# A change to a kernel

A Trainium2 kernel in raw Bass. Each change is traced through the code before it is run; then its result is given, and at the end why.

## The kernel

This version passes the check below. Parts that the changes do not touch are left out, as marked.

~~~python
from contextlib import ExitStack
import concourse.bass as bass
from concourse import mybir
F32 = mybir.dt.float32
BF16 = mybir.dt.bfloat16
I32 = mybir.dt.int32
ALU = mybir.AluOpType
ACT = mybir.ActivationFunctionType
AX = mybir.AxisListType
P = 128
T = 8192
NT = T // P
NB = 32
E = 8
C = 128
HID = 512
SL = 256
NX0 = 2 * T // SL + E - 1
NX1 = 2 * T // SL
# ... lines 20 to 24 left out
KEPT = 22
NF = 3
MOE_AFTER = 19
SENT_FROM = 6
ROUTED_BY = [6, 7, 8, 9]
NP = NB // 2
MOMENTS = [9, 8, 7, 5, 6, 3, 2, 4, 1, 0]
def view(ap, off, dims):
    return bass.AP(tensor=ap.tensor, offset=ap.offset + off, ap=[list(ap.ap[0])] + [list(d) for d in dims])
# ... lines 34 to 44 left out
def scatter_steps():
    steps, n = {}, 0
    for u in range(53, NU):
        for _ in range((1, 1, 2, 1, 1, 0)[u % 6]):
            if n < 2 * NT and (n != NT or u % 6 == 0):
                steps.setdefault(u, []).append((n % NT, n // NT))
                n += 1
    while n < 2 * NT:
        steps.setdefault(NU, []).append((n % NT, n // NT))
        n += 1
    return steps
def masked_before(u):
    return 4 * (u // 6) + (0, 1, 2, 2, 2, 3)[u % 6]
def pair_of(u):
    if u >= 3 and (u - 3) % 2 == 0 and (u - 3) // 2 < 3 * NB:
        q = (u - 3) // 2
        return q, (0, 1) if q % 3 == 1 else (0, 1, 2, 3)
    if u >= 4 and (u - 4) % 2 == 0 and ((u - 4) // 2) % 3 == 1 and (u - 4) // 2 < 3 * NB:
        return (u - 4) // 2, (2, 3)
# ... lines 64 to 80 stand in the diff
        self.engine, self.sem, self.n = engine, sem, 0
    def mark(self, instruction):
        instruction.then_inc(self.sem, 1)
        self.n += 1
        return self.n
    def wait(self, n=None):
        self.engine.wait_ge(self.sem, self.n if n is None else n)
class Sems:
    pass
class Mem:
    pass
def memory(nc, ctx, a, out):
    m = Mem()
    def sbx(stack, name, shape, dt=F32):
        return stack.enter_context(nc.sbuf_tensor("s_" + name, shape, dt))
# ... lines 96 to 99 left out
    m.PS = [ps[:, 512 * k:512 * k + 512] for k in range(8)]
    m.PA = ps[:, 0:1024]
    m.PB = [ps[:, 1024 + 1024 * k:2048 + 1024 * k] for k in range(2)]
    m.xd0 = nc.dram_tensor("xd0", (NX0 * SL, ROW), F32, kind="Internal").ap()
    m.xd1 = nc.dram_tensor("xd1", (NX1 * SL + 2 * T, ROW), F32, kind="Internal").ap()
    m.yd0 = nc.dram_tensor("yd0", (NX0 * SL + 2 * T, C), F32, kind="Internal").ap()
    m.yd1 = nc.dram_tensor("yd1", (NX1 * SL + 2 * T, C), F32, kind="Internal").ap()
    m.yr0, m.yr1 = m.yd0[NX0 * SL:, :], m.yd1[NX1 * SL:, :]
    m.yk0, m.yk1 = (y.rearrange("(k i p) c -> k p i c", p=P, k=2) for y in (m.yr0, m.yr1))
    m.x1d = nc.dram_tensor("x1d", (T, C), F32, kind="Internal").ap().rearrange("(i p) c -> p i c", p=P)
# ... lines 110 to 112 left out
    m.XN = m.XNp[:, :, 0:C]
    m.place = m.XNp[:, :, C]
    m.to = [sb(f"to{k}", [P, 2], I32) for k in range(8)]
    m.XTp = sb("XT", [P, T + 16])
    m.XT = m.XTp[:, 8:8 + T]
    m.RS = sb("RS", [P, T])
    m.ident = sb("ident", [P, P])
# ... lines 120 to 139 left out
    m.mk = [small[:, 154 + j:155 + j] for j in range(4)]
# ... lines 141 to 157 left out
    at = ExitStack()
    m.SC = sbx(at, "SC", [P, NT, E])
    m.upb = sbx(at, "upb", [P, E, 4])
    m.big = sbx(at, "big", [P, E, 72])
    m.r0 = routing(at, "r0")
    m.r0.sc = m.SC
    m.zero = sbx(at, "zero", [P, 16 * ROW])
    m.cs = sbx(at, "cs", [P, 512])
    m.W0 = sbx(at, "W0", [P, 9, P])
    m.RT = [sbx(at, f"RT{k}", [P, 512]) for k in range(2)]
    m.RQ = [sbx(at, f"RQ{k}", [P, 256]) for k in range(2)]
    m.KK = [sbx(at, f"KK{k}", [P, 2, 256]) for k in range(2)]
    m.QM = [sbx(at, f"QM{k}", [P, 2, 4, 256]) for k in range(2)]
    m.S1 = [sbx(at, f"S1{k}", [P, 1024]) for k in range(3)]
    m.PP = [sbx(at, f"PP{k}", [P, 1024]) for k in range(4)]
    m.VM = [sbx(at, f"VM{k}", [P, 2, 16, 32]) for k in range(2)]
    at.close()
    es = ExitStack()
    m.DBt = [sbx(es, f"DBt{k}", [P, C]) for k in range(5)]
    x = m.x0 = Mem()
    x.n, x.base, x.NWB, x.NXB = NX0, 0, 5, 6
    x.W = [sbx(es, f"W0_{k}", [P, 2, 512]) for k in range(5)]
    x.X = [sbx(es, f"X0_{k}", [P, 2, ROW]) for k in range(6)]
    x.XG = [sbx(es, f"XG0_{k}", [P, SL]) for k in range(2)]
    x.HH = [sbx(es, f"HH0_{k}", [P, 4, SL]) for k in range(2)]
    x.Y = [sbx(es, f"Y0_{k}", [P, 2, C]) for k in range(4)]
    x.xr = m.xd0[0:NX0 * SL, :].rearrange("(i t p) c -> i p t c", p=P, t=2)
# ... lines 185 to 187 left out
    m.swd = sbx(es, "swd", [P, 4, C])
    m.sbu = sbx(es, "sbu", [P, 4])
    m.sbd = sbx(es, "sbd", [P, C])
    m.WO = sbx(es, "WO", [P, C])
    m.YG = [sbx(es, f"YG{k}", [P, 4, 2, C]) for k in range(3)]
    m.U = [sbx(es, f"U{k}", [P, 4, C]) for k in range(2)]
    m.EX = [sbx(es, f"EX{k}", [P, 4, C]) for k in range(2)]
    m.XB = [sbx(es, f"XB{k}", [P, 4, C]) for k in range(5)]
# ... lines 196 to 198 left out
    taken = [0]
# ... lines 200 to 207 left out
    m.W1 = from_rs([3, P])
    m.OW = from_rs([P])
    m.OB = from_rs([C])
    m.MQ = from_rs([2, P], BF16)
    m.AUG = from_rs([16, P], BF16)
    m.MVt = [from_rs([256], BF16) for k in range(2)]
    m.rs_constants = taken[0]
    m.MM = [from_rs([2, 16]) for k in range(2)]
    m.MR = from_rs([2, 16])
    m.MS = [from_rs([2, P], BF16) for k in range(2)]
# ... lines 218 to 235 stand in the diff
    m.YC = sbx(bt, "YC", [P, 256])
    r.O = sbx(bt, "r1O", [P, 2, NT, E])
    r.O2 = r.O[:].rearrange("p k i e -> p (k i) e")
    r.pos, r.sf = sbx(bt, "r1pos", [P, 2 * NT]), sbx(bt, "r1sf", [P, 2 * NT])
    r.base, r.cnt = sbx(bt, "r1base", [P, 4, E]), sbx(bt, "r1cnt", [P, E])
    m.small1 = sbx(bt, "small1", [P, 2 * NT])
    m.mx = sbx(bt, "mx", [P, NT])
    r.SA, r.TS = (m.SS[:, 20 + 8 * k:28 + 8 * k, :].rearrange("p a (i e) -> p (a i) e", e=E) for k in range(2))
    r.row = r.SA[0:33, 0:NT, :].rearrange("p i e -> p (i e)")
    r.sc = m.LG
    x = m.x1 = Mem()
    x.n, x.base, x.NWB, x.NXB = NX1, NX0, 2, 6
    x.W = [sbx(bt, f"W1_{k}", [P, 2, 512]) for k in range(2)]
    x.X = [sbx(bt, f"X1_{k}", [P, 2, ROW]) for k in range(6)]
    m.b1s, m.b2s = sbx(bt, "b1s", [P, E, 4]), sbx(bt, "b2s", [P, E, C])
    bt.close()
# ... lines 252 to 264 left out
    x.XG = [carve([SL]) for k in range(2)]
    x.HH = [carve([4, SL]) for k in range(2)]
    x.Y = [carve([2, C]) for k in range(4)]
    x.xr = m.xd1[0:NX1 * SL, :].rearrange("(i t p) c -> i p t c", p=P, t=2)
    x.yd = m.yd1
    carve = carver()
    m.ZG = [carve([8 * C]).rearrange("p (c k n) -> p c k n", c=4, k=2) for k in range(NF)]
    m.ZU = [carve([4, C]) for k in range(NF)]
    m.ZE = [carve([4, C]) for k in range(NF)]
    m.ZX = [carve([4, C]) for k in range(NF)]
    return m
def semaphores(nc, ctx):
# ... lines 277 to 281 left out
    s.zero_y, s.placed, s.to, s.nb, s.norm_a, s.cnt_row = (sem(n) for n in (
        "l_zero_y", "placed", "to", "nb", "norm_a", "cnt_row"))
# ... lines 284 to 292 left out
    s.turn, s.xg, s.eup, s.eact, s.edown, s.y = (sem(n) for n in ("turn", "xg", "eup", "eact", "edown", "y"))
    s.W = [[sem(f"l_W{n}_{k}") for k in range((5, 2)[n])] for n in range(2)]
    s.X = [[sem(f"l_X{n}_{k}") for k in range(6)] for n in range(2)]
# ... lines 296 to 302 left out
    s.zw, s.zv, s.xw, s.qp, s.kp, s.vp, s.qs, s.ks, s.vn, s.q4, s.k4 = (sem(n) for n in (
        "zw", "zv", "xw", "qp", "kp", "vp", "qs", "ks", "vn", "q4", "k4"))
    s.scl_a, s.scl, s.max, s.maxv, s.neg, s.mturn, s.mvt = (sem(n) for n in (
        "scl_a", "scl", "max", "maxv", "neg", "mturn", "mvt"))
    s.sc, s.ex, s.wv, s.rec, s.yn, s.o1, s.given = (sem(n) for n in ("sc", "ex", "wv", "rec", "yn", "o1", "given"))
    s.zg = [sem(f"l_zg{k}") for k in range(NF)]
    s.zx = [sem(f"l_zx{k}") for k in range(NF)]
    s.out = [sem(f"l_out{k}") for k in range(NF)]
    s.fcomb, s.ftanh, s.taken, s.fex, s.fx = (sem(n) for n in ("fcomb", "ftanh", "taken", "fex", "fx"))
# ... lines 312 to 326 left out
def expert_rows(e, m, s, x, n):
    X, Y = s.X[n], s.Y[n]
    def load(i):
        k = i - x.NXB
        if k >= 0:
            e.wait_ge(s.turn, x.base + k + 1)
            e.wait_ge(s.to, x.base + k + 1)
        e.dma_start(x.X[i % x.NXB][:], x.xr[i]).then_inc(X[i % x.NXB], 16)
# ... lines 335 to 366 left out
def load_last(e, m, s, p):
    z = p % NF
    if p >= NF:
        e.wait_ge(s.fcomb, p - NF + 1)
    for k in range(2):
        e.dma_start(m.ZG[z][:, :, k, :], m.yk1[k][:, 4 * p:4 * p + 4, :]).then_inc(s.zg[z], 16)
    if p >= NF:
        e.wait_ge(s.out[z], 16 * (p // NF))
    e.dma_start(m.ZX[z], m.x1d[:, 4 * p:4 * p + 4, :]).then_inc(s.zx[z], 16)
def second_constants(e, m, s):
    a = m.a
    e.wait_ge(s.oproj, -(-m.rs_constants // 512))
    for d, src in ((m.W1, a["w1a"].rearrange("c (m n) -> c m n", m=3)), (m.OW, a["o_w"]),
# ... lines 380 to 383 left out
        e.dma_start(d, src).then_inc(s.c1, 16)
# ... lines 385 to 394 left out
def sync_program(e, m, s):
# ... lines 396 to 403 left out
    for d, filled in ((m.xd0, s.zero), (m.xd1[0:NX1 * SL, :], s.zero), (m.yr1, s.zero_y)):
# ... lines 405 to 440 left out
    for p in range(NF):
        load_last(e, m, s, p)
    for p in range(NP):
        e.wait_ge(s.fx, p + 1)
        e.dma_start(m.ov[:, 4 * p:4 * p + 4, :], m.ZX[p % NF]).then_inc(s.out[p % NF], 16)
        if p + NF < NP:
            load_last(e, m, s, p + NF)
    for k in range(NF):
        e.wait_ge(s.out[k], 16 * len(range(k, NP, NF)))
def scatter_rows(e, m, xd, sem, i, k):
    e.indirect_dma_start(out=xd, out_offset=bass.IndirectOffsetOnAxis(ap=m.slots[:, k, i:i + 1], axis=0),
                         in_=m.XNp[:, i, 0:C + 1], in_offset=None).then_inc(sem, 16)
def places(e, m, s, x, choice, upto):
    e.tensor_scalar(m.place, m.row[:, 0:NT], float(x.n * SL + choice * T), None, ALU.add).then_inc(s.placed, 1)
    e.wait_ge(s.placed, upto)
def expert_results(e, m, s, x, n):
    for i in range(x.n):
        to = m.to[i % 8]
# ... lines 459 to 463 left out
def query_sum(e, m, s, b, x):
    q, rt = 2 * b + x // 2, m.RT[0]
    e.wait_ge(s.rt, 4 * b + x + 1)
    if q >= 2:
        e.wait_ge(s.qm, q - 1)
    e.tensor_tensor(m.RQ[q % 2][:], rt[:, 0:256], rt[:, 256:512], ALU.add).then_inc(s.rq, 1)
def causal(e, m, s, u):
    sel = m.S1[u % 3][:].rearrange("p (b q) -> p b q", q=P)
    e.wait_ge(s.ev1, u + 1)
# ... lines 473 to 485 stand in the diff
        e.wait_ge(s.wv, 2 * t)
    elif n in (1, 2, 5, 6):
        e.wait_ge(s.sc, 4 * t + {1: 1, 2: 2, 5: 3, 6: 4}[n])
    elif n == 3:
        e.wait_ge(s.kp, min(t + 3, NB))
    elif n == 4:
        e.wait_ge(s.wv, 2 * t + 1)
    elif n == 7:
# ... lines 494 to 496 left out
def gpsimd_program(e, m, s):
    half = m.pw[:, 0:1]
    e.memset(m.XTp[:, 0:8], 0.0)
    e.memset(m.XTp[:, T + 8:T + 16], 0.0).then_inc(s.zvm, 1)
# ... lines 501 to 530 left out
    for g in range(NG + 3):
# ... lines 532 to 535 left out
        if g == NG - 7:
# ... lines 537 to 539 left out
            e.memset(view(m.ON[:], 0, [[40, 4], [1, 8]]), 1.0).then_inc(s.zv, 1)
        if g == NG - 5:
            e.memset(m.VN[1][:], 0.0).then_inc(s.zv, 1)
        if g == NG - 3:
            for x in (m.XW[0][:], m.XW[1][:], m.XW[2][:], m.MS[0], m.MS[1]):
# ... lines 545 to 551 left out
    for t in range(NB):
        rows = scatters.get(t, [])
        at = sorted(MOMENTS[10 - len(rows):])
        for n in range(10):
            if n == 4 and t + 3 < NB:
                windows(e, m, s, t + 3)
            slot_moment(e, s, t, n)
            if n in at:
                i, k = rows[at.index(n)]
                e.wait_ge(s.slots, 2)
                if (i, k) == (0, 1):
                    e.wait_ge(s.scat1, 16 * NT)
                    places(e, m, s, m.x1, 1, 4)
                scatter_rows(e, m, m.xd1, s.scat1, i, k)
# ... lines 566 to 571 stand in the diff
def query_masks(e, m, s, b, kind, js):
    q = 2 * b + kind
    e.wait_ge(s.rq, q + 1)
    if b >= 2:
        e.wait_ge((s.sc1, s.sc2)[kind], 6 * (b - 1))
    for j in js:
        i = e.mul(m.QM[b % 2][:, kind, j, :], m.RQ[q % 2][:], m.mk[j])
        if j == 3:
            i.then_inc(s.qm, 1)
def value_copy(e, m, s, b):
    dst = view(m.VM[b % 2][:], 0, [[128, 8], [40, 4], [1, 8]])
    src = m.PS[7][:, 0:256].rearrange("p (g h d) -> p g h d", g=8, h=4)
# ... lines 584 to 587 left out
    e.copy(dst, src).then_inc(s.vm, 1)
def first_scores_copy(e, m, s, u):
# ... lines 590 to 592 left out
    e.mul(m.S1[u % 3][:], m.PA, 1.0 / 64.0).then_inc(s.ev1, 1)
def queries_copy(e, m, s, b):
# ... lines 595 to 598 left out
    e.copy(m.QS[b % 3][:], m.PS[7 if b >= 3 else 0][:, 0:256]).then_inc(s.qs, 1)
def queries_apart(e, m, s, b, js):
    e.wait_ge(s.qs, b + 1)
    if b >= 2:
        e.wait_ge(s.sc, 4 * (b - 1))
    for j in js:
        i = e.mul(m.Q4[b % 2][:, j, :], m.QS[b % 3][:], m.mk[j])
        if j == 3:
            i.then_inc(s.q4, 1)
def keys_copy(e, m, s, b):
    e.wait_ge(s.kp, b + 1)
# ... lines 610 to 622 stand in the diff
    src = m.PS[7 if b else 2].rearrange("p (g h d) -> p g h d", g=16, h=4)
    e.wait_ge(s.vp, b + 1)
    e.wait_ge(s.zv, 4)
    if b >= 2:
        e.wait_ge(s.wv, 2 * (b - 1))
    e.copy(dst, src).then_inc(s.vn, 1)
def maximum_copy(e, m, s, b):
    e.wait_ge(s.mturn, b + 1)
    e.wait_ge(s.qp, min(b + 3, NB))
    if b >= 2:
        e.wait_ge(s.sc, 4 * (b - 1))
    e.copy(m.MVt[b % 2][64:128, :], m.PS[7][64:128, 256:384].bitcast(BF16)).then_inc(s.mvt, 1)
def exponents(e, m, s, b, hp):
    n = 2 * b + hp
    for half in range(2):
# ... lines 638 to 640 left out
        e.activation(m.PX[hp][:, 2 * half:2 * half + 2, :].rearrange("p r n -> p (r n)"),
                     m.ps[:, (2 + 2 * half) * 512:(4 + 2 * half) * 512], ACT.Exp, scale=m.scl[:, 0:1]).then_inc(s.ex, 1)
def expert_act(e, m, s, x, n, func, bias):
# ... lines 644 to 647 left out
    for i in range(x.n):
        for j in range(4):
# ... lines 650 to 652 left out
            e.activation(x.HH[i % 2][:, j, :], m.PS[j][:, 0:SL], func, bias=bias(i, j)).then_inc(s.eact, 1)
# ... lines 654 to 661 left out
def end_act(e, m, s, g, k):
    if k == 0:
# ... lines 664 to 666 left out
        for c in range(4):
            i = e.activation(m.EX[g % 2][:, c, :], m.U[g % 2][:, c, :], ACT.Tanh, scale=m.am[g % 2][:, 4 + c:5 + c])
        i.then_inc(s.tanh, 1)
    if k == 1:
        e.wait_ge(s.xpose, 17 + g)
        e.copy(m.XT[:, g * 512:g * 512 + 512], m.PS[7][:]).then_inc(s.xt, 1)
    if k == 2:
        e.wait_ge(s.lg1, g + 1)
        e.copy(m.LG[:, 4 * g:4 * g + 4, :].rearrange("p c n -> p (c n)"), m.PS[7][:, 0:4 * E]).then_inc(s.lg_sb, 1)
def scalar_program(e, m, s):
    a = m.a
    for dst, src in ((m.ident[:], a["c_ident"]), (m.small[:], a["c_small"]), (m.wgA[:, 0, :], a["g0"]),
                     (m.wgA[:, 1, :], a["g1"]), (m.bias8[:], a["bias"].partition_broadcast(P)),
                     (m.scl[:], a["us"].partition_broadcast(P))):
        e.dma_start(dst, src).then_inc(s.const, 16)
    e.wait_ge(s.const, 96)
    e.copy(m.identb[:], m.ident[:])
    e.dma_start(m.upb[:], a["up_b"].rearrange("e (p j) -> p e j", j=4)).then_inc(s.upb, 16)
    route_consts(e, m, s, m.r0)
    for k in range(9):
        if k < 8:
            e.wait_ge(s.nb, k + 1)
            for i in range(8 * k, 8 * k + 5):
                ins = e.activation(m.XN[:, i, :], m.XN[:, i, :], ACT.Identity, bias=m.nb[:, i:i + 1], scale=m.rstd[:, i:i + 1])
            ins.then_inc(s.norm_a, 1)
# ... lines 692 to 694 left out
        for g in (2 * k - 2, 2 * k - 1):
            if k >= 1:
                e.wait_ge(s.xpose, g + 1)
                e.copy(m.XT[:, g * 512:g * 512 + 512], m.PS[g % 2][:]).then_inc(s.xt, 1)
    query_masks(e, m, s, 0, 1, range(4))
    for u in range(-1, NU + 4):
# ... lines 701 to 706 left out
        if u < 0:
            e.wait_ge(s.gate, 1)
            e.activation(m.SC[:], m.SC[:], ACT.Exp, scale=-1.0).then_inc(s.gate_exp, 1)
            continue
# ... lines 711 to 715 left out
        if v == 2 and b >= 1:
            e.wait_ge(s.pv, 3 * b)
            e.copy(m.RS[:, (b - 1) * 256:b * 256], m.PS[6][:, 0:256]).then_inc(s.yt, 1)
# ... lines 719 to 721 left out
    for g in range(NG):
# ... lines 723 to 726 left out
        if g == NG - 2:
            e.activation(m.scl[:, 1:2], m.scl[:, 0:1], ACT.Exp, scale=-1.0).then_inc(s.scl_a, 1)
# ... lines 729 to 752 left out
    for t in range(NB + 1):
# ... lines 754 to 759 left out
            exponents(e, m, s, t, 0)
        if t < 2:
            end_act(e, m, s, NG - 2 + t, 2)
        if t + 2 < NB:
            keys_copy(e, m, s, t + 2)
            keys_apart(e, m, s, t + 2)
        if t + 1 < NB:
            value_pad(e, m, s, t + 1)
        for p in pairs_combined(t):
# ... lines 769 to 775 stand in the diff
            exponents(e, m, s, t, 1)
        if t + 1 < NB:
            queries_apart(e, m, s, t + 1, (2, 3))
            maximum_copy(e, m, s, t + 1)
        if t + 3 < NB:
            queries_copy(e, m, s, t + 3)
        if t == MOE_AFTER:
            expert_act(e, m, s, m.x1, 1, ACT.Relu, lambda i, j: m.b1s[:, i // 8, j:j + 1])
def route_dve(e, m, s, o, r, layer):
# ... lines 785 to 791 left out
    for k in range(2):
        o.wait()
        o.mark(e.tensor_reduce(mm[:, k, :], cur, AX.X, ALU.max))
# ... lines 795 to 799 left out
        o.mark(e.tensor_tensor(c1, c1, k3, ALU.mult))
        yield
        o.wait()
        o.mark(e.tensor_reduce(rr, c1, AX.X, ALU.max))
        yield
        o.wait()
        if k == 0:
# ... lines 807 to 809 left out
            o.mark(e.scalar_tensor_tensor(s2, O[:, 0, :, :], -4.0, cur, ALU.mult, ALU.add))
# ... lines 811 to 815 left out
    o.mark(e.tensor_tensor(rr, mm[:, 0, :], mm[:, 1, :], ALU.add))
    if layer == 0:
        o.wait()
        o.mark(e.tensor_scalar(rr, rr, 1e-6, None, ALU.add))
# ... lines 820 to 822 left out
    o.mark(e.tensor_tensor(m.wgt[:], mm, bcast(rr, 1, 2), ALU.mult))
# ... lines 824 to 830 left out
    e.tensor_tensor(SA, bcast(r.low[:], 2, E), bcast(r.cnt[:], 1, 2 * NT), ALU.mult).then_inc(s.rank, 1)
    yield
    ex, inc, cnt = TS, SA, base[:, 3, :]
    if layer == 0:
# ... lines 835 to 841 left out
        o.mark(e.tensor_reduce(base[:, 0, :], b64, AX.X, ALU.add))
# ... lines 843 to 845 left out
        for q in range(1, E):
            o.wait()
            o.mark(e.tensor_tensor(base[:, 1, q:q + 1], base[:, 1, q:q + 1], base[:, 1, q - 1:q], ALU.add))
# ... lines 849 to 851 left out
        o.mark(e.tensor_scalar(base[:, 2, :], base[:, 2, :], float(SL), None, ALU.mult))
        yield
    o.wait()
    for k in range(2):
        half = ex[:, k * NT:(k + 1) * NT, :]
        e.wait_ge(s.low, 2 * layer + k + 1)
        e.tensor_tensor(half, r.O[:, k, :, :], bank[:].rearrange("p (i e) -> p i e", e=E), ALU.mult).then_inc(s.low_used, 1)
        yield
    e.wait_ge(s.low_used, 2 * layer + 2)
    o.mark(e.tensor_reduce(pos[:], ex, AX.X, ALU.add))
# ... lines 862 to 864 left out
    o.mark(e.tensor_tensor(ex, O2, bcast(bs, 1, 2 * NT), ALU.mult))
    yield
    o.wait()
    o.mark(e.tensor_reduce(sf[:], ex, AX.X, ALU.add))
# ... lines 869 to 872 left out
    if layer == 0:
        o.mark(e.tensor_tensor(sf[:], sf[:], pos[:], ALU.add))
        o.wait()
        e.tensor_copy(fl, sf[:]).then_inc(s.slots, 1)
        yield
        return
    vgh = inc.rearrange("p i e -> p (i e)")
    v, g, h = (vgh[:, 2 * NT * q:2 * NT * (q + 1)] for q in range(3))
    o.mark(e.tensor_scalar(v, pos[:], float(CAP), None, ALU.is_lt))
    e.tensor_scalar(g, pos[:], float(CAP - 1), None, ALU.min)
    e.drain()
# ... lines 884 to 890 stand in the diff
    o.wait()
    o.mark(e.tensor_tensor(h, h, g, ALU.subtract))
    yield
    o.mark(e.tensor_scalar(pos[:], v, -1.0, 1.0, ALU.mult, ALU.add))
    o.wait()
    o.mark(e.tensor_tensor(h, h, pos[:], ALU.mult))
    o.wait()
    o.mark(e.tensor_tensor(h, h, g, ALU.add))
# ... lines 899 to 901 left out
def gate_first(e, m, s, o):
# ... lines 903 to 905 left out
    e.tensor_tensor(sc[:], m.PS[6][:].rearrange("p (i e) -> p i e", e=E), bcast(m.bias8[:], 1, NT), ALU.add).then_inc(s.gate, 1)
    yield
    e.wait_ge(s.gate_exp, 1)
    o.mark(e.tensor_scalar(sc[:], sc[:], 1.0, None, ALU.add))
# ... lines 910 to 918 left out
    o.mark(e.tensor_reduce(eid, m.big[:].rearrange("p e i -> p i e"), AX.X, ALU.add))
# ... lines 920 to 923 left out
    o.mark(e.tensor_scalar(ixf, eid, float(P), m.pcol, ALU.mult, ALU.add))
# ... lines 925 to 932 left out
    for q in range(E):
        o.mark(e.tensor_scalar(oh, eid, float(q), None, ALU.is_equal))
        o.wait()
        o.mark(e.tensor_tensor(ub2, bcast(oh, 2, 4), bcast(m.upb[:, q, :], 1, 72), ALU.mult))
        o.wait()
        if q < E - 1:
            o.mark(e.tensor_tensor(UB, UB, ub2, ALU.add))
        else:
            e.tensor_tensor(UB, UB, ub2, ALU.add).then_inc(s.ub, 1)
        yield
def gate_second(e, m, s, o):
    mx, sc = m.mx, m.LG
    e.wait_ge(s.lg_sb, NG)
    o.mark(e.tensor_reduce(mx[:], sc[:], AX.X, ALU.max))
# ... lines 947 to 951 left out
    o.mark(e.tensor_reduce(mx[:], sc[:], AX.X, ALU.add))
# ... lines 953 to 955 left out
    o.mark(e.tensor_tensor(sc[:], sc[:], bcast(mx[:], 2, E), ALU.mult))
    yield
    yield from route_dve(e, m, s, o, m.r1, 1)
def statistics(e, m, s, o, i0, n, src, w6, tmp):
    done = [o.mark(e.bn_stats(w6[:, k, :], src[:, k, :])) for k in range(n)]
# ... lines 961 to 965 left out
    e.tensor_scalar(tmp[:, 0:n], m.mv[:, i0:i0 + n, 1], 1e-5, None, ALU.add).then_inc(s.var, 1)
def normalise(e, m, s, i0, n, src):
    for k in range(n):
        i = e.tensor_scalar(m.XN[:, i0 + k, :], src[:, k, :], m.mv[:, i0 + k, 0:1], m.rstd[:, i0 + k:i0 + k + 1],
                            ALU.subtract, ALU.mult)
    i.then_inc(s.norm, 1)
def rotate(e, m, s, b, x):
# ... lines 973 to 977 left out
    e.tensor_tensor(rt[:], m.PS[7], m.cs[:], ALU.mult).then_inc(s.rt, 1)
    if x % 2 == 1:
# ... lines 980 to 982 left out
        e.tensor_tensor(m.KK[b % 2][:, x // 2, :], rt[:, 0:256], rt[:, 256:512], ALU.add).then_inc(s.ka, 1)
def end_dve(e, m, s, o, g, k):
    U, YG, X, am = m.U[g % 2], m.YG[g % 3], m.XB[g % 5], m.am[g % 2]
    if k == 0:
# ... lines 987 to 989 left out
        for c in range(4):
            o.mark(e.scalar_tensor_tensor(U[:, c, :], YG[:, c, 0, :], m.wgt[:, 0, 4 * g + c:4 * g + c + 1],
                                          shared[:, c * P:(c + 1) * P], ALU.mult, ALU.add))
        for c in range(4):
            o.wait(o.n - 3 + c)
            i = e.scalar_tensor_tensor(U[:, c, :], YG[:, c, 1, :], m.wgt[:, 1, 4 * g + c:4 * g + c + 1], U[:, c, :],
                                       ALU.mult, ALU.add)
        i.then_inc(s.comb, 1)
        e.wait_ge(s.comb, g + 1)
        o.mark(e.tensor_tensor(U[:], U[:], bcast(m.sbd[:], 1, 4), ALU.add))
        o.wait()
        o.mark(e.tensor_reduce(am[:, 0:4], U[:], AX.X, ALU.max, apply_absolute_value=True))
        o.wait()
        o.mark(e.tensor_scalar(am[:, 4:8], am[:, 0:4], 0.1, 1e-6, ALU.mult, ALU.add))
# ... lines 1004 to 1006 left out
        e.tensor_scalar(am[:, 4:8], am[:, 0:4], 0.05, None, ALU.mult).then_inc(s.u, 1)
    if k == 1:
        e.wait_ge(s.tanh, g + 1)
        o.mark(e.scalar_tensor_tensor(U[:], m.EX[g % 2][:], 1.0, U[:], ALU.add, ALU.mult))
        o.wait()
        e.wait_ge(s.oproj, g + 1)
        for c in range(4):
            i = e.scalar_tensor_tensor(U[:, c, :], m.PS[projected(g)][:, c * P:(c + 1) * P], am[:, 4 + c:5 + c], U[:, c, :],
                                       ALU.mult, ALU.mult)
# ... lines 1016 to 1018 left out
        e.tensor_tensor(X[:], U[:], X[:], ALU.add).then_inc(s.x1, 1)
# ... lines 1020 to 1022 left out
        statistics(e, m, s, o, 4 * g, 4, X, m.w6[g % 2], m.tmp[g % 4])
    if k == 2:
        e.wait_ge(s.rstd, 9 + g)
        normalise(e, m, s, 4 * g, 4, X)
def maxima_dve(e, m, s, b, hf):
    n = 2 * b + hf
    for rp in (1, 0):
        e.wait_ge(s.max, 2 * n + 2 - rp)
        if b >= 2 and hf == 0 and rp == 1:
            e.wait_ge(s.neg, b - 1)
        e.tensor_reduce(m.MM[b % 2][:, hf, 8 * rp:8 * rp + 8],
                        m.ps[:, 1024 * rp:1024 * rp + 1024].rearrange("p (x n) -> p x n", x=8), AX.X, ALU.max).then_inc(s.maxv, 1)
# ... lines 1035 to 1047 left out
def divide_second(e, m, s, b):
    e.wait_ge(s.wv, 2 * b + 2)
    e.reciprocal(m.RC[:], m.PS[6][:, 256:512]).then_inc(s.rec, 1)
    e.wait_ge(s.rec, b + 1)
    if b >= 1:
        e.wait_ge(s.o1, b)
    e.tensor_tensor(m.YC[:], m.PS[6][:, 0:256], m.RC[:], ALU.mult).then_inc(s.yn, 1)
def keep_second(e, m, s, b):
    at = 2 * (b % KEPT)
    e.wait_ge(s.o1, b + 1)
    if b >= KEPT:
        e.wait_ge(s.taken, (b - KEPT) // 2 + 1)
    e.tensor_tensor(m.SS[:, at:at + 2, :], m.PS[6][:, 0:256].rearrange("p (c n) -> p c n", c=2), bcast(m.OB, 1, 2),
                    ALU.add).then_inc(s.given, 1)
def combine_last(e, m, s, o, p):
    z = p % NF
    U, ZG = m.ZU[z], m.ZG[z]
    e.wait_ge(s.zg[z], 32 * (p // NF + 1))
    if p >= NF:
        e.wait_ge(s.fx, p - NF + 1)
    for c in range(4):
        o.mark(e.tensor_scalar(U[:, c, :], ZG[:, c, 0, :], m.wgt[:, 0, 4 * p + c:4 * p + c + 1], None, ALU.mult))
    for c in range(4):
        o.wait(o.n - 3 + c)
        i = e.scalar_tensor_tensor(U[:, c, :], ZG[:, c, 1, :], m.wgt[:, 1, 4 * p + c:4 * p + c + 1], U[:, c, :],
# ... lines 1073 to 1089 stand in the diff
    def turned(i):
# ... lines 1091 to 1097 stand in the diff
        e.tensor_tensor(m.to[i % 8][:], x.X[i % x.NXB][:, :, C], m.row[:, 2 * i:2 * i + 2], ALU.max).then_inc(s.to, 1)
    def result(i):
        e.wait_ge(s.edown, x.base + i + 1)
        if n == 0:
            e.wait_ge(s.W[0][i % x.NWB], 48 * (i // x.NWB + 1))
        if i >= 4:
            e.wait_ge(s.Y[n][i % 4], 32 * (i // 4))
# ... lines 1105 to 1115 stand in the diff
    e.memset(m.pw[:], -0.5)
    def norm_statistics(k):
        e.wait_ge(s.x[k], 16)
        if k >= 2:
            e.wait_ge(s.rstd, k - 1)
        statistics(e, m, s, o, 8 * k, 8, m.XN[:, 8 * k:8 * k + 8, :], m.w6[k % 2], m.tmp[k % 2])
    norm_statistics(0)
    for k in range(8):
        if k < 7:
            norm_statistics(k + 1)
        e.wait_ge(s.rstd, k + 1)
        e.scalar_tensor_tensor(m.nb[:, 8 * k:8 * k + 8], m.mv[:, 8 * k:8 * k + 8, 0], -1.0, m.rstd[:, 8 * k:8 * k + 8],
                               ALU.mult, ALU.mult).then_inc(s.nb, 1)
# ... lines 1129 to 1136 left out
    for u in range(-1, NU + 4):
        v, b = u % 6, u // 6
        if 0 <= u < NU:
# ... lines 1140 to 1146 left out
            e.tensor_tensor(m.PP[u % 4][:], m.PB[u % 2], m.S1[u % 3][:], ALU.mult).then_inc(s.prod, 1)
# ... lines 1148 to 1156 left out
    for g in range(NG):
# ... lines 1158 to 1160 left out
        if g == NG - 1:
            maxima_dve(e, m, s, 0, 0)
        if g >= 1:
            end_dve(e, m, s, o, g - 1, 1)
    end_dve(e, m, s, o, NG - 3, 2)
    maxima_dve(e, m, s, 0, 1)
    split_max(e, m, s, o, 0)
    end_dve(e, m, s, o, NG - 2, 2)
    e.wait_ge(s.scl_a, 1)
    o.mark(e.tensor_scalar(m.scl[:, 1:2], m.scl[:, 1:2], 1.0, None, ALU.add))
    o.wait()
    o.mark(e.reciprocal(m.scl[:, 1:2], m.scl[:, 1:2]))
    o.wait()
# ... lines 1174 to 1180 stand in the diff
        if t in (4, 5):
            next(gate)
        if t >= 1 and t - 1 != MOE_AFTER:
            divide_second(e, m, s, t - 1)
        for _ in range({3: 2, 4: 1}.get(t, 0)):
            next(gate)
        for p in pairs_combined(t):
            combine_last(e, m, s, o, p)
        if t >= 1 and t - 1 != MOE_AFTER:
            keep_second(e, m, s, t - 1)
        if t + 1 < NB:
            maxima_dve(e, m, s, t + 1, 1)
        if t == 5:
            next(gate)
        if t + 1 < NB:
            split_max(e, m, s, o, t + 1)
        if t == 0:
            end_dve(e, m, s, o, NG - 1, 2)
        for _ in range({1: 1, 2: 7, 3: 4, 4: 1}.get(t, 0)):
            next(gate)
        if t == 5:
            for _ in gate:
# ... lines 1203 to 1211 stand in the diff
    e.wait_ge(s.const, (128, 176)[layer])
    for k in range(2):
        i = e.matmul(m.PS[7][32 * k:32 * k + 1, :], r.ones[:, 0:1], r.O[:, k, :, :].rearrange("p i e -> p (i e)"), start=True,
                     stop=True)
    i.then_inc(s.cnt, 1)
def route_total(e, m, s, r):
    e.wait_ge(s.cnt_sb, 32)
    e.matmul(m.PS[7][:, 0:E], r.ones[:], r.cnt[:], start=True, stop=True).then_inc(s.total, 1)
def route_ranks(e, m, s, r, layer, k):
# ... lines 1221 to 1275 left out
def weigh_first(e, m, s, q, heads):
# ... lines 1277 to 1284 left out
    for h in heads:
        for c in range(4):
            i = e.matmul(m.PS[6][32 * c:32 * c + 32, qc * P:(qc + 1) * P], m.VM[b % 2][:, kc, 4 * c + h, :],
                         m.PP[(2 * q + c // 2) % 4][:, (c % 2) * 512 + h * P:(c % 2) * 512 + (h + 1) * P],
                         start=(pair == 0 and h == 0), stop=(h == 3 and pair != 1), skip_group_check=True)
    if heads[-1] == 3:
        i.then_inc(s.pv, 1)
def queries_second(e, m, s, b):
# ... lines 1293 to 1299 left out
    e.matmul(m.PS[7 if b >= 3 else 0][:, 0:256], m.W1[:, 0, :], m.XT[:, b * 256:b * 256 + 256], start=True,
             stop=True).then_inc(s.qp, 1)
def keys_second(e, m, s, b):
    e.wait_ge(s.xw, b + 1)
    e.wait_ge(s.qs, b + 1)
    if b == 1:
        e.wait_ge(s.ks, 1)
    if b in (2, 3):
        e.wait_ge(s.lg_sb, NG - 3 + b)
    if b >= 3:
        e.wait_ge(s.mvt, b - 1)
    if b == 6:
# ... lines 1312 to 1319 stand in the diff
        e.wait_ge(s.ks, min(b + 2, NB))
    if b == 6:
        e.wait_ge(s.low_used, 4)
# ... lines 1323 to 1329 stand in the diff
    if hf == 0:
        e.wait_ge(s.qs, b + 1)
        e.wait_ge(s.k4, b + 1)
        if b == 0:
            e.wait_ge(s.qs, 3)
            e.wait_ge(s.ks, 2)
            e.wait_ge(s.vn, 1)
# ... lines 1337 to 1342 stand in the diff
        e.wait_ge(s.maxv, 2 * (2 * b + hf))
    for q2 in range(2):
# ... lines 1345 to 1351 stand in the diff
        if r % 2 == 1:
            i.then_inc(s.max, 1)
def turn_max(e, m, s, b):
    e.wait_ge(s.neg, b + 1)
    if b >= 1:
        e.wait_ge(s.vn, b + 1)
    else:
        e.wait_ge(s.lg_sb, NG - 2)
    for hf in range(2):
        i = e.transpose(m.PS[7][:, 256 + hf * 64:256 + hf * 64 + 64].bitcast(BF16), m.MS[b % 2][:, hf, :], m.identb[:])
    i.then_inc(s.mturn, 1)
def second_scores(e, m, s, b, hp):
    k = b % 2
    e.wait_ge(s.q4, b + 1)
    e.wait_ge(s.ks, b + 1)
    e.wait_ge(s.maxv, min(4 * (b + 1) + 2 * hp + 1, 4 * NB))
    if 2 * b + hp >= 1:
        e.wait_ge(s.ex, 4 * b + 2 * hp)
    else:
        e.wait_ge(s.comb, NG)
# ... lines 1372 to 1378 stand in the diff
    e.wait_ge(s.mvt, b + 1)
    for r in range(4):
        for x in range(2):
            i = e.matmul(m.PS[2 + r][:, x * 256:(x + 1) * 256], m.AUG[:, 4 * r + 2 * hp + x, :], m.MVt[k], start=False,
                         stop=True, skip_group_check=True)
        if r % 2 == 1:
            i.then_inc(s.sc, 1)
def weigh(e, m, s, b, hp):
    P4, PX = m.PS[6], m.PX[hp]
    e.wait_ge(s.ex, 4 * b + 2 * hp + 2)
    e.wait_ge(s.vn, b + 1)
    e.wait_ge(s.zv, 4)
    if hp == 0 and b >= 1:
        e.wait_ge(s.given, b)
    if hp == 0 and b == 0:
        e.wait_ge(s.p6, NG)
    for x in range(2):
        hh = 2 * hp + x
        for qb in range(4):
            for c in range(4):
                e.matmul(P4[32 * c:32 * c + 32, qb * 64:qb * 64 + 64], m.VN[b % 2][:, qb, 4 * c + hh, :],
                         PX[:, c, x * 256 + qb * 64:x * 256 + qb * 64 + 64],
                         start=(hh == 0 and qb == 0), stop=(hh == 3), skip_group_check=True)
        for c in range(4):
            i = e.matmul(P4[32 * c:32 * c + 32, 256:512], m.ON[:, hh, :], PX[:, c, x * 256:x * 256 + 256],
                         start=False, stop=(hh == 3), skip_group_check=True)
    i.then_inc(s.wv, 1)
def output_second(e, m, s, b):
    e.wait_ge(s.yn, b + 1)
    for c in range(2):
        i = e.matmul(m.PS[6][:, c * P:(c + 1) * P], m.YC[:, c * P:(c + 1) * P], m.OW, start=True, stop=True)
    i.then_inc(s.o1, 1)
def expert_pe(e, m, s, x, n):
    PS = m.PS
    def weights(i):
        if n == 0:
            e.wait_ge(s.W[0][i % x.NWB], 48 * (i // x.NWB + 1))
            return x.W[i % x.NWB]
        k = i // (CAP // SL)
        e.wait_ge(s.W[1][k % 2], 32 * (k // 2 + 1))
        return x.W[k % 2]
    def turn(i):
        e.wait_ge(s.X[n][i % x.NXB], 16 * (i // x.NXB + 1))
# ... lines 1422 to 1428 stand in the diff
        e.wait_ge(s.xg, x.base + i + 1)
        for j in range(4):
            if x.base + i >= 1:
                e.wait_ge(s.eact, 4 * (x.base + i - 1) + j + 1)
            e.matmul(PS[j][:, 0:SL], W[:, 0, j * P:(j + 1) * P], x.XG[i % 2][:], start=True, stop=True).then_inc(s.eup, 1)
    def down(i):
        W = weights(i)
        e.wait_ge(s.eact, 4 * (x.base + i) + 4)
        if x.base + i >= 2:
            e.wait_ge(s.y, x.base + i - 1)
        for c in range(2):
            for j in range(4):
                ins = e.matmul(PS[4 + i % 2][:, c * P:(c + 1) * P], x.HH[i % 2][:, j, c * P:(c + 1) * P],
                               W[:, 1, j * C:(j + 1) * C], start=(j == 0), stop=(j == 3))
# ... lines 1443 to 1453 stand in the diff
        n = 4 * g + j
        if n >= 3:
            e.wait_ge(s.hact, n - 2)
        e.matmul(m.PS[n % 3], m.swu[:, j * P:(j + 1) * P], m.XT[:, g * 512:(g + 1) * 512], start=True, stop=True).then_inc(s.sup, 1)
def shared_down(e, m, s, g):
    pb = m.PS[4 + g % 2]
    e.wait_ge(s.hact, 4 * g + 4)
    if g < 2:
        e.wait_ge(s.y, NX0)
# ... lines 1463 to 1469 left out
def end_pe(e, m, s, g, k):
# ... lines 1471 to 1477 left out
    if k == 1:
# ... lines 1479 to 1481 left out
        for c in range(4):
            i = e.transpose(m.PS[7][:, c * P:(c + 1) * P], m.XN[:, 4 * g + c, :], m.ident[:])
# ... lines 1484 to 1493 left out
def tensor_program(e, m, s):
    PS = m.PS
# ... lines 1496 to 1498 left out
    for k in range(8):
        e.wait_ge(s.norm, k + 1)
        e.wait_ge(s.norm_a, k + 1)
        for q in range(2):
# ... lines 1503 to 1505 left out
            for j in range(4):
                i = e.transpose(PS[q][:, j * P:(j + 1) * P], m.XN[:, 4 * g + j, :], m.ident[:])
# ... lines 1508 to 1522 left out
    for u in range(-1, NU + 4):
# ... lines 1524 to 1526 left out
        if u < 0:
            projection(e, m, s, 1, 1)
            continue
# ... lines 1530 to 1571 left out
    keys_second(e, m, s, 1)
    end_pe(e, m, s, NG - 4, 1)
    queries_second(e, m, s, 2)
    maxima_pe(e, m, s, 0, 0)
    end_pe(e, m, s, NG - 4, 2)
    maxima_pe(e, m, s, 0, 1)
    end_pe(e, m, s, NG - 3, 1)
    end_pe(e, m, s, NG - 1, 0)
    end_pe(e, m, s, NG - 3, 2)
# ... lines 1581 to 1588 stand in the diff
            e.wait_ge(s.mvt, t + 1)
            e.wait_ge(s.qs, t + 3)
        if t < 2:
            end_pe(e, m, s, NG - 2 + t, 1)
        if t == 4:
            route_counts(e, m, s, m.r1, 1)
        if t == 5:
            route_ranks(e, m, s, m.r1, 1, 0)
        if t < NB:
# ... lines 1598 to 1603 left out
        if t >= 1 and t - 1 != MOE_AFTER:
            output_second(e, m, s, t - 1)
        if t + 1 < NB:
            maxima_pe(e, m, s, t + 1, 1)
        if t == 5:
            e.wait_ge(s.ks, 8)
            route_ranks(e, m, s, m.r1, 1, 1)
        if t + 1 < NB:
            values_second(e, m, s, t + 1)
        if t < NB:
            weigh(e, m, s, t, 0)
            second_scores(e, m, s, t, 1)
            less_maximum(e, m, s, t, 1)
        if t + 1 < NB:
            turn_max(e, m, s, t + 1)
        if t + 3 < NB:
# ... lines 1620 to 1633 stand in the diff
        s = semaphores(nc, ctx)
        sync_program(nc.sync, m, s)
        scalar_program(nc.scalar, m, s)
        vector_program(nc.vector, m, s)
        gpsimd_program(nc.gpsimd, m, s)
        tensor_program(nc.tensor, m, s)
def _bf16(x):
    import numpy as np
    u = np.ascontiguousarray(x, np.float32).view(np.uint32)
    return ((u + 0x7FFF + ((u >> 16) & 1)) >> 16).astype(np.uint16)
def _rounded(x):
    import numpy as np
    return (_bf16(x).astype(np.uint32) << 16).view(np.float32)
def _constants():
# ... lines 1648 to 1660 left out
    c["c_tok"] = np.tile(NX1 * SL + np.arange(2 * NT, dtype=f) * P, (P, 1)).astype(f)
# ... lines 1662 to 1671 left out
    key = np.full((4, P), -10**6)
# ... lines 1673 to 1677 left out
    mk = np.zeros((64, 4, 64), f)
    for q in range(4):
# ... lines 1680 to 1683 left out
        mk[:, q, :] = m.T[64:128]
    c["c_mq"] = _bf16(mq.reshape(P, 2 * P))
    c["c_mv"] = _bf16(mk.reshape(64, 256))
# ... lines 1687 to 1695 left out
def kernel(**inputs):
# ... lines 1697 to 1707 left out
    arrays = {
        "x": g["L0_attn_x"].reshape(T, C),
# ... lines 1710 to 1722 left out
    out = nc.dram_tensor("out_0", (T, C), mb.dt.float32, kind="ExternalOutput").ap()
    program(nc, aps, out)
    r = run_bass_kernel_spmd(nc, [arrays], core_ids=[0])
    return r.results[0]["out_0"].reshape(NB, 256, C)
~~~

## The check

Each version is built for the chip and then run in the instruction-level simulator with its race detector on. The run must end, and the outputs must be finite and agree with the reference within bounds. A version can fail by a data race, a semaphore race, a deadlock, NaN or inf, wrong values, a read of memory that it has not written, or a refusal by the build. The simulator fills memory that was never written with NaN and refuses most reads of bytes that still belong to an earlier tile. The race detector takes semaphore waits and drains, with what follows from them, as order. Queue order serves between TensorE's matmuls and transposes, except in the row-tile case below; on another engine it does not order a compute instruction's write after an earlier compute instruction's read, whatever the distance. It also counts as data races, when nothing orders them, two engines on one PSUM bank and 32-partition quadrant, reads included; two matmuls from different row tiles of one tiling mode into one bank and quadrant; and two Pool instructions in which different Q7 cores both read or both write the same 16 partitions, the cores being counted from each operand's start partition. A wait on an engine's compute instruction covers its earlier compute instructions. Most reads of SBUF or PSUM bytes last written under another tensor's name are refused, padding included.

## Change 1, to the kernel above

~~~diff
--- before.py
+++ after.py
@@ -64,17 +64,18 @@
     return None, ()
 def scatter_slots():
     slots, n = {}, 0
-    first = SENT_FROM
-    for t in range(first, MOE_AFTER + 1):
-        upto = -(-2 * NT * (t + 1 - first) // (MOE_AFTER + 1 - first))
+    full = MOE_AFTER - SENT_FROM
+    for t in range(SENT_FROM, MOE_AFTER + 1):
+        upto = 2 * NT if t == MOE_AFTER else -(-(2 * NT - 4) * (t + 1 - SENT_FROM) // full)
         slots[t] = [(k % NT, k // NT) for k in range(n, upto)]
         n = upto
-    assert n == 2 * NT
     return slots
 def projected(g):
     return 3 if g % 2 == 1 and g < NG - 1 else 6
+def single_keys(keys):
+    return view(keys, 0, [[128, 5], [1, 64]])
 def pairs_combined(t):
-    first = MOE_AFTER + 1
+    first = MOE_AFTER + 2
     return [p for p in range(NP) if first + p * (NB + 1 - first) // NP == t]
 class Order:
     def __init__(self, engine, sem):
@@ -218,18 +219,18 @@
     m.SS = from_rs([2 * KEPT, C])
     assert taken[0] <= NT * C
     bt = ExitStack()
-    m.XW = [sbx(bt, f"XW{k}", [P, 4, P]) for k in range(3)]
+    m.XW = [sbx(bt, f"XW{k}", [P, 576]) for k in range(3)]
     m.QS = [sbx(bt, f"QS{k}", [P, 256]) for k in range(2)]
-    m.KS = [sbx(bt, f"KS{k}", [P, 4, P]) for k in range(2)]
-    m.K4 = [sbx(bt, "K40", [P, 4, 4, P])]
+    m.KS = [sbx(bt, f"KS{k}", [P, 576]) for k in range(2)]
+    m.K4 = [sbx(bt, "K40", [P, 4, 320])]
     m.Q4 = [sbx(bt, "Q40", [P, 4, 256])]
     m.ON = sbx(bt, "ON", [P, 4, 32])
     m.VN = [sbx(bt, f"VN{k}", [P, 4, 16, 32]) for k in range(2)]
     m.QS.append(sbx(bt, "QS2", [P, 256]))
     r = m.r1 = Mem()
     r.low, r.ones = sbx(bt, "r1low", [P, P]), sbx(bt, "r1ones", [P, P])
-    m.KS.append(sbx(bt, "KS2", [P, 4, P]))
-    m.K4.append(sbx(bt, "K41", [P, 4, 4, P]))
+    m.KS.append(sbx(bt, "KS2", [P, 576]))
+    m.K4.append(sbx(bt, "K41", [P, 4, 320]))
     m.Q4.append(sbx(bt, "Q41", [P, 4, 256]))
     m.PX = [sbx(bt, f"PX{k}", [P, 4, 512]) for k in range(2)]
     m.RC = sbx(bt, "RC", [P, 256])
@@ -473,13 +474,14 @@
     e.affine_select(out=sel, in_=sel, pattern=[[0, 8], [1, P]], compare_op=ALU.is_ge, fill=0.0, base=0,
                     channel_multiplier=-1).then_inc(s.mask, 1)
 def windows(e, m, s, b):
-    src, dst = m.XTp[:], m.XW[b % 3][:].rearrange("p q n -> p (q n)")
+    src, dst = m.XTp[:], m.XW[b % 3][:]
     e.wait_ge(s.zw, 3)
     if b >= 3:
         e.wait_ge(s.kp, b - 2)
         e.wait_ge(s.vp, b - 2)
-    e.tensor_copy(view(dst, 0, [[128, 4], [1, 64]]), view(src, b * 256 + 8, [[0, 4], [4, 64]]))
-    e.tensor_copy(view(dst, 64, [[128, 4], [3, 20], [1, 3]]), view(src, b * 256 + 1, [[64, 4], [4, 20], [1, 3]])
+    e.tensor_copy(view(dst, 64, [[128, 4], [1, 64]]), view(src, b * 256 + 8, [[0, 4], [4, 64]]))
+    e.tensor_copy(view(dst, 0, [[1, 64]]), view(src, b * 256 + 8, [[4, 64]]))
+    e.tensor_copy(view(dst, 128, [[128, 4], [3, 20], [1, 3]]), view(src, b * 256 + 1, [[64, 4], [4, 20], [1, 3]])
                   ).then_inc(s.xw, 1)
 def slot_moment(e, s, t, n):
     if n == 0 and t >= 1:
@@ -566,6 +568,11 @@
         if t == MOE_AFTER:
             e.wait_ge(s.zero_y, 128)
             expert_results(e, m, s, m.x1, 1)
+        for p in pairs_combined(t):
+            sum_last(e, m, s, p)
+    for p in pairs_combined(NB):
+        if p < NP - 1:
+            sum_last(e, m, s, p)
 def route_consts(e, m, s, r):
     e.dma_start(r.low[:], m.a["c_low"]).then_inc(s.const, 16)
     e.dma_start(r.ones[:], m.a["c_ones"]).then_inc(s.const, 16)
@@ -610,13 +617,15 @@
     if b >= 3:
         e.wait_ge(s.sc, 4 * (b - 2))
         e.wait_ge(s.k4, b - 2)
-    e.copy(m.KS[b % 3][:].rearrange("p q n -> p (q n)"), m.PS[7 if b >= 2 else 1]).then_inc(s.ks, 1)
+    src, dst = m.PS[7 if b >= 2 else 1], m.KS[b % 3][:]
+    e.copy(view(dst, 64, [[128, 4], [1, 64]]), view(src, 0, [[0, 4], [1, 64]]))
+    e.copy(single_keys(dst), src[:, 0:320].rearrange("p (q n) -> p q n", n=64)).then_inc(s.ks, 1)
 def keys_apart(e, m, s, b):
     e.wait_ge(s.ks, b + 1)
     if b >= 2:
         e.wait_ge(s.max, 4 * (b - 1))
     for j in range(4):
-        i = e.mul(m.K4[b % 2][:, j, :, :], m.KS[b % 3][:], m.mk[j])
+        i = e.mul(m.K4[b % 2][:, j, :].rearrange("p (q n) -> p q n", n=64), single_keys(m.KS[b % 3][:]), m.mk[j])
     i.then_inc(s.k4, 1)
 def value_pad(e, m, s, b):
     dst = view(m.VN[b % 2][:], 0, [[128, 16], [40, 4], [1, 8]])
@@ -769,7 +778,7 @@
             e.wait_ge(s.fcomb, p + 1)
             if p >= NF:
                 e.wait_ge(s.fex, p - NF + 1)
-            e.activation(m.ZE[p % NF], m.ZU[p % NF], ACT.Tanh, scale=0.5).then_inc(s.ftanh, 1)
+            e.activation(m.ZE[p % NF], m.ZU[p % NF], ACT.Tanh).then_inc(s.ftanh, 1)
         if t + 1 < NB:
             queries_apart(e, m, s, t + 1, (0, 1))
         if t < NB:
@@ -884,7 +893,7 @@
     o.mark(e.tensor_tensor(g, g, sf[:], ALU.add))
     yield
     wf = m.wgt[:].rearrange("p k i -> p (k i)")
-    e.tensor_tensor(wf, wf, v, ALU.mult)
+    e.scalar_tensor_tensor(wf, wf, 0.5, v, ALU.mult, ALU.mult)
     e.wait_ge(s.const, 176)
     o.wait()
     o.mark(e.tensor_scalar(h, m.small1[:], m.pcol, None, ALU.add))
@@ -1073,17 +1082,22 @@
                                    ALU.mult, ALU.add)
     i.then_inc(s.fcomb, 1)
 def gate_last(e, m, s, p):
-    z, at = p % NF, 4 * (p % (KEPT // 2))
+    z = p % NF
     U = m.ZU[z]
     e.wait_ge(s.fcomb, p + 1)
     e.wait_ge(s.ftanh, p + 1)
+    e.scalar_tensor_tensor(U, m.ZE[z], 1.0, U, ALU.add, ALU.mult).then_inc(s.fex, 1)
+def sum_last(e, m, s, p):
+    z, at = p % NF, 4 * (p % (KEPT // 2))
+    U = m.ZU[z]
+    e.wait_ge(s.fex, p + 1)
     e.wait_ge(s.given, 2 * p + 2)
+    if p == NP - 1:
+        e.wait_ge(s.fx, p)
     e.tensor_tensor(U, U, m.SS[:, at:at + 4, :], ALU.mult).then_inc(s.taken, 1)
     e.wait_ge(s.taken, p + 1)
-    e.scalar_tensor_tensor(U, m.ZE[z], 1.0, U, ALU.add, ALU.mult).then_inc(s.fex, 1)
-    e.wait_ge(s.fex, p + 1)
     e.wait_ge(s.zx[z], 16 * (p // NF + 1))
-    e.scalar_tensor_tensor(m.ZX[z], U, 0.5, m.ZX[z], ALU.mult, ALU.add).then_inc(s.fx, 1)
+    e.tensor_tensor(m.ZX[z], U, m.ZX[z], ALU.add).then_inc(s.fx, 1)
 def expert_dve(e, m, s, x, n, bias):
     if n == 1:
         e.wait_ge(s.bb, 32)
@@ -1091,7 +1105,7 @@
         e.wait_ge(s.turn, x.base + i + 1)
         if x.base + i >= 2:
             e.wait_ge(s.eup, 4 * (x.base + i - 1))
-        e.tensor_copy(x.XG[i % 2][:], m.PS[6 + i % 2][:, 0:SL]).then_inc(s.xg, 1)
+        e.tensor_copy(x.XG[i % 2][:], m.PS[6 + (i + n) % 2][:, 0:SL]).then_inc(s.xg, 1)
         e.wait_ge(s.X[n][i % x.NXB], 16 * (i // x.NXB + 1))
         if i >= 8:
             e.wait_ge(s.Y[n][i % 4], 32 * (i // 4 - 1))
@@ -1105,11 +1119,16 @@
         e.tensor_tensor(x.Y[i % 4][:], m.PS[4 + i % 2][:, 0:SL].rearrange("p (t c) -> p t c", t=2),
                         bcast(bias(i), 1, 2), ALU.add).then_inc(s.y, 1)
     turned(0)
+    if n == 1:
+        divide_second(e, m, s, MOE_AFTER)
+        keep_second(e, m, s, MOE_AFTER)
     for i in range(x.n):
         if i + 1 < x.n:
             turned(i + 1)
         if i >= 1:
             result(i - 1)
+    if n == 1:
+        maxima_dve(e, m, s, MOE_AFTER + 2, 0)
     result(x.n - 1)
 def vector_program(e, m, s):
     o = Order(e, s.v_seq)
@@ -1174,7 +1193,7 @@
     e.tensor_scalar(m.scl[:, 0:1], m.scl[:, 1:2], 8.0 ** -0.5, None, ALU.mult).then_inc(s.scl, 1)
     gate = gate_second(e, m, s, o)
     for t in range(NB + 1):
-        if t + 1 < NB:
+        if t + 1 < NB and t != MOE_AFTER + 1:
             maxima_dve(e, m, s, t + 1, 0)
         if t == 0:
             end_dve(e, m, s, o, NG - 1, 1)
@@ -1203,9 +1222,9 @@
                 pass
         for p in pairs_combined(t):
             gate_last(e, m, s, p)
+            if p == NP - 1:
+                sum_last(e, m, s, p)
         if t == MOE_AFTER:
-            divide_second(e, m, s, t)
-            keep_second(e, m, s, t)
             expert_dve(e, m, s, m.x1, 1, lambda i: m.b2s[:, i // 8, :])
 def route_counts(e, m, s, r, layer):
     e.wait_ge(s.onehot, layer + 1)
@@ -1312,8 +1331,7 @@
         e.wait_ge(s.cnt_row, 2)
     if b == 7:
         e.wait_ge(s.low_used, 3)
-    e.matmul(m.PS[7 if b >= 2 else 1], m.W1[:, 1, :], m.XW[b % 3][:].rearrange("p q n -> p (q n)"), start=True,
-             stop=True).then_inc(s.kp, 1)
+    e.matmul(m.PS[7 if b >= 2 else 1][:, 0:320], m.W1[:, 1, :], single_keys(m.XW[b % 3][:]), start=True, stop=True).then_inc(s.kp, 1)
 def values_second(e, m, s, b):
     e.wait_ge(s.xw, b + 1)
     if b:
@@ -1323,7 +1341,7 @@
     if b == NB - 1:
         e.wait_ge(s.mvt, NB - 1)
     for q in range(4):
-        i = e.matmul(m.PS[7 if b else 2][:, q * P:(q + 1) * P], m.XW[b % 3][:, q, :], m.W1[:, 2, :], start=True, stop=True)
+        i = e.matmul(m.PS[7 if b else 2][:, q * P:(q + 1) * P], m.XW[b % 3][:, 64 + q * P:64 + (q + 1) * P], m.W1[:, 2, :], start=True, stop=True)
     i.then_inc(s.vp, 1)
 def maxima_pe(e, m, s, b, hf):
     x2 = b % 2
@@ -1337,6 +1355,8 @@
             e.wait_ge(s.p6, NG - 2)
         if b >= 2:
             e.wait_ge(s.ex, 4 * (b - 2) + 3)
+        if b == MOE_AFTER + 2:
+            e.wait_ge(s.eact, 4 * (NX0 + NX1))
     elif b >= 1:
         e.wait_ge(s.ex, 4 * (b - 1) + 1)
     if 2 * b + hf >= 1:
@@ -1345,7 +1365,7 @@
         for r in range(4):
             qb = 2 * hf + q2
             e.matmul(m.PS[r][64 * q2:64 * q2 + 64, :], m.QS[b % 3][32 * r:32 * r + 32, qb * 64:qb * 64 + 64],
-                     m.K4[x2][32 * r:32 * r + 32, :, qb, :], start=True, stop=False, skip_group_check=True)
+                     view(m.K4[x2][32 * r:32 * r + 32, :, :], 0, [[320, 4], [64 + 64 * qb, 2], [1, 64]]), start=True, stop=False, skip_group_check=True)
     for r in (2, 3, 0, 1):
         near = m.PS[r].rearrange("p (h n) -> p h n", h=4)[:, :, 64:128]
         i = e.matmul(near, m.identb[:], bcast(m.MQ[:, hf, 64:128], 1, 4), start=False, stop=True, skip_group_check=True)
@@ -1372,7 +1392,7 @@
     for qb in range(4):
         for r in range(4):
             out = m.PS[2 + r].rearrange("p (x q n) -> p x q n", x=2, q=4)[:, :, qb, :]
-            e.matmul(out, m.KS[b % 3][32 * r:32 * r + 32, qb, :], m.Q4[k][32 * r:32 * r + 32, 2 * hp:2 * hp + 2, qb * 64:qb * 64 + 64],
+            e.matmul(out, m.KS[b % 3][32 * r:32 * r + 32, 64 + qb * P:64 + (qb + 1) * P], m.Q4[k][32 * r:32 * r + 32, 2 * hp:2 * hp + 2, qb * 64:qb * 64 + 64],
                      start=(qb == 0), stop=False, skip_group_check=True)
 def less_maximum(e, m, s, b, hp):
     k = b % 2
@@ -1422,7 +1442,7 @@
         if x.base + i >= 2:
             e.wait_ge(s.xg, x.base + i - 1)
         for t in range(2):
-            ins = e.transpose(PS[6 + i % 2][:, t * P:(t + 1) * P], x.X[i % x.NXB][:, t, 0:C], m.ident[:])
+            ins = e.transpose(PS[6 + (i + n) % 2][:, t * P:(t + 1) * P], x.X[i % x.NXB][:, t, 0:C], m.ident[:])
         ins.then_inc(s.turn, 1)
     def up(i):
         W = weights(i)
@@ -1443,11 +1463,19 @@
         ins.then_inc(s.edown, 1)
     turn(0)
     for i in range(x.n):
+        if n == 1 and i == 0:
+            up(0)
+            output_second(e, m, s, MOE_AFTER)
+            e.wait_ge(s.given, MOE_AFTER + 1)
+            turn(1)
+            continue
         if i + 1 < x.n:
             turn(i + 1)
         up(i)
         if i >= 1:
             down(i - 1)
+    if n == 1:
+        maxima_pe(e, m, s, MOE_AFTER + 2, 0)
     down(x.n - 1)
 def shared_up(e, m, s, g):
     for j in range(4):
@@ -1581,8 +1609,10 @@
     for t in range(NB + 1):
         if t == 0:
             turn_max(e, m, s, 0)
-        if t + 1 < NB:
+        if t + 1 < NB and t != MOE_AFTER + 1:
             maxima_pe(e, m, s, t + 1, 0)
+        if t == MOE_AFTER + 1:
+            e.wait_ge(s.y, NX0 + NX1)
         if t >= 1 and t - 1 != MOE_AFTER:
             weigh(e, m, s, t - 1, 1)
         if t in (0, 1, 4, 5):
@@ -1620,14 +1650,11 @@
             queries_second(e, m, s, t + 3)
         if t == MOE_AFTER:
             weigh(e, m, s, t, 1)
-            output_second(e, m, s, t)
             e.wait_ge(s.maxv, 4 * t + 8)
             e.wait_ge(s.ex, 4 * t + 4)
-            e.wait_ge(s.given, t + 1)
             e.wait_ge(s.mvt, t + 2)
             e.wait_ge(s.qs, t + 4)
             expert_pe(e, m, s, m.x1, 1)
-            e.wait_ge(s.y, NX0 + NX1)
 def program(nc, a, out):
     with ExitStack() as ctx:
         m = memory(nc, ctx, a, out)
~~~

### Trace

**Step 1. Hunks in order.**
- `scatter_slots`: 124 rows over t=6..18, four at t=19. `single_keys` is new. `pairs_combined` starts at 21.
- `XW`, `KS` become [P,576], `K4` [P,4,320]; later `bt` tensors move.
- `windows`: three Pool copies. Pool gains `sum_last` (`ZU`, `SS`, `ZX`; `taken`, `fx`).
- `keys_copy`, `keys_apart`: new layout, PS[7]/PS[1].
- Tanh scale is dropped; `wf` takes 0.5; `gate_last` is split.
- Expert layer 1: banks `6 + (i + n) % 2`; `divide_second`, `output_second`, `keep_second` of 19 and maxima of 21 move inside the expert phase.
- `keys_second`, `values_second`, `maxima_pe`, `second_scores`: new slices. The `y` wait moves to t=20.

**Step 2. scatter_slots.** full=13. t=6 gives ceil(9.54)=10 rows, t=18 ends at 124, t=19 sends 4. No step exceeds 10, the length of `MOMENTS`. At t=19 the moments are `[2,4,1,0]`, waiting at most on `wv` 39, which precedes the experts on PE.

**Step 3. XW bytes.** Common windows land at 64–127, 192–255, 320–383, 448–511 and 0–63. Near windows land at 128–187, 256–315, 384–443, 512–571. Are 188–191 and the like ever written? `for x in (m.XW[0][:], ...)` takes whole tensors, and `windows` waits `zw` 3. `single_keys` reaches 4·128+63=575, inside 576. `values_second` slice q=3 is 448–575, common then near, the old order.

**Step 4. KS and K4.** `keys_second` writes 320 columns: common, then near 0..3. The first copy repeats common at 64+128q; the second fills 0–63 and 128+128q. So `64 + qb*P` gives common, near. The second copy carries `ks`, and a wait on it covers the first. For `maxima_pe`, `[[320,4],[64+64*qb,2],[1,64]]` takes columns 0–63 and 64+64qb onward; qb=3 ends at 319. Output is 4·128=512, one bank, and `near` at 64:128 still matches. Among the 32-row matmuls, row tile r alone writes bank r in this group.

**Step 5. The algebra.** Halved `wgt` makes U' = u/2, so (tanh(U')+1)·U'·SS equals the old 0.5·(tanh(u/2)+1)·u·SS. The changed `wf` line lies after the layer 0 `return`, so layer 0 keeps its weights.

**Step 6. sum_last on Pool.** pairs: t=21 gets p=0,1; t=22 p=2; t=24 p=4,5; t=31 p=14; t=32 p=15. Pool does 0..14 and DVE does 15. The operands `ZU`, `SS`, `ZX` are all SBUF; the Trainium skill's PSUM page bars GpSimd from PSUM only, so as to memory these operands are legal.
- Between the two Pool operations stands `e.wait_ge(s.taken, p + 1)`, which the skill's GPSIMD page requires for dependence across cores and which also serves here.
- `taken` and `fx` now have two incrementers. DVE's sixteenth follows `e.wait_ge(s.fx, p)` with p=15, after Pool's last, so no earlier wait can be met by the wrong one.
- `ZU` reuse: `combine_last` waits `fx` p-2, covering Pool's read for p-3. `ZE` reuse waits `fex`. `SS` reuse waits `taken`.

**Step 7. Can Pool and DVE lock?** DVE t=23 keeps b=22 and waits `taken` 1, from Pool's t=21. DVE t=24 combines p=5 and waits `fx` 3, from Pool's t=22. Pool's t=21 tail waits `fex` from DVE t=21 and `given` 2. At t=31, p=14 needs `given` 30, which DVE makes at t=30. At t=32 `keep_second` 31 precedes p=15. Pool's tail delays `windows(t+4)`, which Pool makes only after `kp` t+4 at t+1, so its key use is later still. No cycle appears.

**Step 8. Expert entry, t=19.** Base is 71. `turn(0)` writes PS[7]. Its old readers: `qs` 23 and `mvt` 21 are waited for, `values_second(20)` waited `ks` 22, and `turn_max(20)` waited `vn` 21. PS[6] still holds `weigh`'s result. DVE copies PS[7] in `turned(0)`, then divides; PE does `up(0)`, waiting only on `xg` 72, then `output_second` after `yn` 20. `keep_second` waits `o1` 20. `e.wait_ge(s.given, MOE_AFTER + 1)` precedes `turn(1)` into PS[6]. The `given` wait removed from t=19 is thus restored, and `up(0)` is not repeated because of `continue`.

**Step 9. Expert end.** PE runs `up(63)`, `down(62)`, maxima (21,0), `down(63)`. Could PS[0..3] still be read by ACT? `eact` 540 = 4·135 covers all. `maxv` 84 and `k4` 22 are already made. DVE runs `result(62)`, reads `max` 85 and 86, then `result(63)`. `down(63)` needs `y` 133, made by `result(61)`. It writes PS[5] while DVE reads banks 0–3.

At t=20 both loops skip maxima (21,0). PE waits `y` 135 before `keys_second` in PS[7] and `weigh` in PS[6], covering the last expert copies. `second_scores(20,0)` waits `maxv` 85, the read of PS[2] and PS[3], before writing there.

**Step 10. Space and overlays.** `bt` after `K41` starts 1152 floats lower (+64 for each of six, −768 for each of two). Does a moved tensor meet a live `es` tensor? Early ones (`XW`..`r1ones`) stay in low expert-phase bytes. Later ones, such as `PX`, `RC`, `small1`, `x.W`, may lie over `U`, `EX` or `XB`. ROW and the waits on the loads of `x.W` and `small1` are left out, so this stays open and is not guessed at. Total growth is negative.

**Step 11. Weighing.** Every printed access has a closing wait. The riskiest new access is the early maxima write into PS[0..3], closed by `e.wait_ge(s.eact, 4 * (NX0 + NX1))`; next is Pool's `ZU` update, closed by the `fx` wait. What remains is an unordered overlay from the moved addresses, possible but not shown. The forecast is a pass.

Verdict before the run: it passes the check (chance of passing: 70 in 100).

### Result

The version passed the check. It also gave the right result on a Trainium2 chip.

## Why change 1 passed

A near version failed with a semaphore race:

~~~text
SemaphoreRace: DVE (I-12033) increments semaphore 252:taken from 15 to 16 and is not ordered after Pool (I-15337)'s wait for it >= 14, which can be met by Pool (I-15335) (incremented it to 14) and also by this update: on hardware the wait may pass after either.
~~~

From that version to this one:

~~~diff
--- before.py
+++ after.py
@@ -1093,4 +1093,6 @@
     e.wait_ge(s.fex, p + 1)
     e.wait_ge(s.given, 2 * p + 2)
+    if p == NP - 1:
+        e.wait_ge(s.fx, p)
     e.tensor_tensor(U, U, m.SS[:, at:at + 4, :], ALU.mult).then_inc(s.taken, 1)
     e.wait_ge(s.taken, p + 1)
~~~

The place most easily broken is `taken`, which the change gives two incrementers: Pool runs `sum_last` for p=0 to 14, DVE for p=15. Both run `e.tensor_tensor(U, U, m.SS[:, at:at + 4, :], ALU.mult).then_inc(s.taken, 1)` and then `e.wait_ge(s.taken, p + 1)`.

What keeps it right is `if p == NP - 1: e.wait_ge(s.fx, p)`. With NP=16 DVE waits for `fx` 15. Pool makes that with its last add, which it issues after its own wait for `taken` 15. So every Pool wait on `taken` has passed before DVE's increment, and `fx` likewise reaches 15 before DVE's sixteenth.

The near version lacks exactly those two lines. Its message says DVE's increment of `taken` from 15 to 16 is not ordered after Pool's wait for >= 14, which that update could also meet. Without the `fx` wait, DVE needs only `fex` 16 and `given` 32 at that point, and neither follows from Pool's waits for `taken` 14 and 15 or from the fourteenth and fifteenth increments that they count: `combine_last` of p=15 has waited only for `fx` 13. The deciding rule: an increment that an earlier wait did not count but that could also satisfy it must be ordered after that wait or after the increments that the wait counted.

The `given` wait before `turn(1)` and the `eact` wait before the early maxima close the bank risks; no run without them is shown (not run).

The trace in hindsight. The forecast was right. Step 6 decided it: it names the two incrementers and the `fx` wait with p=15. One clause of step 8 is false: `up(0)` does not wait only on `xg` 72, since it also waits for its weights' `W` semaphore and for `eact` 281 to 284; the order argued there does not depend on it. Recounted: ten rows at t=6 and 124 through t=18, 576 and 320 columns, p=14 at t=31 and p=15 at t=32, `eact` 540 = 4·(71+64), `maxv` 84 and 85, `max` 85 and 86, and the 1152-float shift (2·768−6·64) agree with the code.

Step 11 ranked the early maxima writes as riskiest and "Pool's `ZU` update" next, without naming `taken`; the near run points to the semaphore.

Step 10 rested on left-out lines and left the overlay of moved `bt` tensors open. The passing check reports no race or stale read there.

To carry over. When work that increments a semaphore is split between two engines, check that the second engine's increment is ordered after every earlier wait it could also meet, or after the increments which that wait counts, here by a wait on what the first engine issues after its own wait.
